# A change to a kernel

A Trainium2 kernel in raw Bass. Each change is traced through the code before it is run; then its result is given, and at the end why.

## The inputs

The reference program's inputs, by name, type and shape:

~~~text
x: float32 [32, 56, 256]
ctx_2048: float32 [32, 1500, 256]
mask_BxS2_bf1: bool [32, 1500]
mask_Bx1xSxS2_ff0: float32 [32, 1, 56, 1500]
L0_xattn_ln1_w: float32 [256]
L0_xattn_ln1_b: float32 [256]
L0_xattn_q_w: float32 [256, 256]
L0_xattn_q_b: float32 [256]
L0_xattn_k_w: float32 [256, 256]
L0_xattn_k_b: float32 [256]
L0_xattn_v_w: float32 [256, 256]
L0_xattn_v_b: float32 [256]
L0_xattn_cproj_w: float32 [256, 256]
L0_xattn_cproj_b: float32 [256]
L0_xattn_ln2_w: float32 [256]
L0_xattn_ln2_b: float32 [256]
L0_xattn_fc_w: float32 [256, 1024]
L0_xattn_fc_b: float32 [1024]
L0_xattn_proj_w: float32 [1024, 256]
L0_xattn_proj_b: float32 [256]
L1_xattn_Wq: float32 [256, 256]
L1_xattn_bq: float32 [256]
L1_xattn_Wk: float32 [256, 64]
L1_xattn_bk: float32 [64]
L1_xattn_Wv: float32 [256, 64]
L1_xattn_bv: float32 [64]
L1_xattn_Wo: float32 [256, 256]
L1_xattn_bo: float32 [256]
L1_xattn_gamma: float32 [256]
L1_xattn_beta: float32 [256]
~~~

## The kernel

This version passes the check below. Parts that the changes do not touch are left out, as marked.

~~~python
from contextlib import ExitStack
import numpy as np
import concourse.bass as bass
from concourse import mybir
F32 = mybir.dt.float32
BF16 = mybir.dt.bfloat16
U8 = mybir.dt.uint8
ALU = mybir.AluOpType
ACT = mybir.ActivationFunctionType
AX = mybir.AxisListType
B, LQ, D, LK = 32, 56, 256, 1500
TOK = B * LQ
# ... lines 13 to 18 left out
COLS = HU * LQ
SLOTS = NKT
# ... lines 21 to 24 left out
NMX = 3
STACK_DMAS = 9
SUB = 2 * LQ
CHUNK = 4 * SUB
NCHUNK = TOK // CHUNK
class Layer:
    def __init__(self, n, heads, kv_heads, eps):
        self.n, self.heads, self.kv, self.eps = n, heads, kv_heads, eps
        self.hd = D // heads
        self.ub = heads // HU
        self.upi = 2 * self.ub
        self.nu = B * self.ub
        self.hk = HU * kv_heads // heads
        self.m_row = 97 if n == 0 else 104
        self.kvd = kv_heads * self.hd
        self.second = 64 if n == 0 else LQ
        self.krows = min(128, self.kvd)
        self.scale = float(self.hd) ** -0.5
        if n == 0:
            self.events = {0: "V", 1: "V", 2: "V", 3: "m", 4: "V", 5: "V", 6: "K", 7: "V", 8: "K", 10: "K"}
        else:
            self.events = {3: "m", 5: "T", 8: "K"}
        self.npr = 3 if n == 0 else 4
        self.vt = NKT // self.ub
        self.v_copies = NKT if n == 0 else NCH
L0 = Layer(0, 16, 16, 1e-5)
L1 = Layer(1, 32, 8, 1e-6)
def wait(eng, sem, n, apart=False):
    if not isinstance(n, int):
        eng.wait_ge(sem, n)
        if apart:
            eng.nop(nofuse=True)
    elif n > 0:
        eng.wait_ge(sem, n)
def attention(nc, ly, q_stack, ctx_t, kmask, amask, wk, bk, wv, k_const, q_const, i2_d, ident_d, key_dram, o_t):
    P = f"a{ly.n}_"
    UB, UPI, NU, HD, HK, NPR = ly.ub, ly.upi, ly.nu, ly.hd, ly.hk, ly.npr
    NI = B // 2
    M = ly.m_row
    CR = 6 * HD
    VW = HD + 1
    OG = 2 if ly.n == 0 else 4
    VROW = ly.kv * VW
    first = ly.n == 0
    with ExitStack() as ctx:
        def sb(name, shape, dt):
            return ctx.enter_context(nc.sbuf_tensor(P + name, shape, dt))
        def pb(name, shape, dt=F32):
            return ctx.enter_context(nc.psum_tensor(P + name, shape, dt))
        def sem(name):
            return ctx.enter_context(nc.semaphore(P + name))
        stack_k = [sb(f"stack_k{i}", [128, HK, LKP], BF16) for i in range(4)]
        stack_q = [sb(f"stack_q{i}", [128, HU, LQ], BF16) for i in range(4)]
        ctxt = [sb(f"ctxt{i}", [128, KT, LK], F32) for i in range(2)]
        k32 = [sb(f"k32_{i}", [128, 4 * KP if first else LK], F32) for i in range(2)]
        k_rest = sb("k_rest", [128, 4 * KP if first else LK], F32)
        k_parts = [sb(f"k_parts{i}", [128, 3, LK], BF16) for i in range(2)]
        v_sb = [sb(f"v_sb{i}", [128, NKT, ly.kv, VW], F32) for i in range(2)]
        probs = [sb(f"probs{i}", [128, COLS], F32) for i in range(NPR)]
        ot_sb = [sb(f"ot_sb{i}", [128, OG, LQ], F32) for i in range(2)]
        w_sb = sb("w_sb", [128, KT, 2, ly.kvd], F32)
        bk_sb = sb("bk_sb", [128, 2], F32)
        ident = sb("ident", [128, 128], F32)
        identb = sb("identb", [128, 128], BF16)
        pair_max = [sb(f"pair_max{i}", [128, 4, NCH], F32) for i in range(2)]
        row_max = sb("row_max", [128, 4], F32)
        max_rest = sb("max_rest", [128, 4], F32)
        neg_parts = [sb(f"neg_parts{i}", [128, 4, 3], BF16) for i in range(2)]
        neg_rows = [sb(f"neg_rows{i}", [3, HU, LQ], BF16) for i in range(2)]
        if not first:
            v_t = [sb(f"v_t{i}", [128, LKP], F32) for i in range(2)]
        if first:
            kmask_sb = [sb(f"kmask{i}", [128, LK], U8) for i in range(2)]
            bias_row = [sb(f"bias_row{i}", [1, LK], BF16) for i in range(2)]
        else:
            mask_f = sb("mask_f", [128, LK], F32)
            mask_rest = sb("mask_rest", [128, LK], F32)
            mask_p = [sb(f"mask_p{i}", [128, LK], BF16) for i in range(2)]
            mask_p2 = [sb(f"mask_p2_{i}", [128, LK], BF16) for i in range(2)]
            mask_01 = [sb(f"mask_01_{i}", [128, LK], F32) for i in range(2)]
            stack_m = [sb(f"stack_m{i}", [128, LKP], BF16) for i in range(2)]
# ... lines 106 to 113 stand in the diff
        s_ctx = [sem(f"ctx_loaded{i}") for i in range(2)]
        s_kstore = [sem(f"key_parts_stored{i}") for i in range(2)]
        s_stack = [sem(f"stack_loaded{i}") for i in range(4)]
        s_neg = [sem(f"neg_rows_loaded{i}") for i in range(2)]
        s_ot = [sem(f"o_t_stored{i}") for i in range(2)]
        s_scored = sem("exp_tile_scored")
        s_exp = sem("exp_done")
        s_pv = sem("probs_used")
        s_otc = sem("o_t_copied")
        s_mxs = sem("max_tile_scored")
        s_mxd = sem("max_tile_reduced")
        s_rm = sem("row_max_steps")
        s_np = sem("neg_parts_done")
        s_pjf = sem("proj_bank_filled")
        s_vd = sem("value_tile_done")
        s_kd = sem("key_chunk_done")
        s_kp = sem("key_part_steps")
        s_vt = sem("value_chunk_copied")
        s_ng = sem("neg_rows_done")
        if first:
            s_bias = sem("bias_row_done")
        else:
            s_mf = sem("mask_loaded")
            s_ms = sem("mask_steps")
            s_m01 = sem("mask_01_done")
            s_m2 = sem("mask_p2_done")
            s_stm = sem("stack_m_loaded")
        def is_in(i, v, total=NU, per=UPI):
            return not isinstance(i, int) or 0 <= per * i + v < total
        def q(i, v, k):
            return (UPI // k) * i + v // k
        def keys_in(tile):
            return min(KP, LK - tile * KP)
        def chunk_len(n):
            return min(4 * KP, LK - 4 * KP * n)
        def chunk(n):
            return slice(4 * KP * n, 4 * KP * n + chunk_len(n))
        def pj_events(i, v, slot):
            found = []
            for e in ly.events.get(slot, ""):
                batch = v // UB
                if e == "m" and is_in(i, v + 1):
                    found.append(("m", 0))
                if e == "V" and is_in(i, batch + 1, B, 2):
                    n = [s for s in sorted(ly.events) if "V" in ly.events[s]].index(slot)
                    found.append(("V", (v % UB) * ly.vt + n))
                if e == "T" and v % UB < NCH and is_in(i, batch + 1, B, 2):
                    found.append(("T", v % UB))
                if e == "K" and is_in(i, batch + 2, B, 2):
                    if first:
                        found.append(("K", [s for s in sorted(ly.events) if "K" in ly.events[s]].index(slot)))
                    elif v % UB < NCH:
                        found.append(("K", v % UB))
            return found
        def all_events(i):
            return [(v, *e) for v in range(UPI) for s in range(SLOTS) for e in pj_events(i, v, s)]
# ... lines 170 to 175 stand in the diff
            with eng.Fori(1, NI - 2) as i:
                body(i)
            body(NI - 2)
            body(NI - 1)
        def stack_count(i, v):
            return 16 * STACK_DMAS * (q(i, v, 4) + 1)
        loads = [(w_sb[:, :, 0, :], wk.rearrange("(k p) n -> p k n", p=128)),
                 (w_sb[:, :, 1, :], wv.rearrange("(k p) n -> p k n", p=128)),
                 (bk_sb[0:ly.krows, 0:ly.kvd // ly.krows], bk[:]),
                 (ident[:], ident_d[:])]
        for s in range(4):
            loads.append((stack_k[s][128 - k_const.shape[0]:, :, 0:LK],
                          k_const.unsqueeze(1).to_broadcast([k_const.shape[0], HK, LK])))
# ... lines 189 to 195 stand in the diff
            eng.wait_ge(s_init, MEMSETS)
# ... lines 197 to 211 stand in the diff
                    if is_in(i, v + 3):
                        w = v + 3
                        s = w % 4
                        wb = w // UB
                        wait(sp, s_scored, SLOTS * (UPI * i + w - 3), apart=True)
                        if first:
                            wait(sp, s_kstore[w % 2], 16 * (q(i, w, 2) + 1), apart=True)
                            wait(sp, s_bias, 2 * i + wb + 1, apart=True)
                            sp.dma_start(stack_k[s][96:97, :, 0:LK],
                                         bias_row[wb % 2][:].unsqueeze(1).to_broadcast([1, HK, LK])
                                         ).then_inc(s_stack[s], 16)
                            src_k = key_dram[w % 4]
                        else:
                            wait(sp, s_kstore[wb % 2], 16 * (i + wb // 2 + 1), apart=True)
                            wait(sp, s_m2, 2 * i + wb + 1, apart=True)
                            sp.dma_start(stack_k[s][CR:CR + LQ, :, 0:LK],
                                         mask_p2[wb % 2][0:LQ, :].unsqueeze(1).to_broadcast([LQ, HK, LK])
                                         ).then_inc(s_stack[s], 16)
                            src_k = key_dram[wb % 2, (w % UB) * HK * HD:(w % UB + 1) * HK * HD]
                        src_k = src_k.rearrange("(d h) p n -> d p h n", d=HD)
                        col = (2 * i + wb) * LQ
                        for r in range(6):
                            sp.dma_start(stack_k[s][r * HD:(r + 1) * HD, :, 0:LK],
                                         src_k[:, K_PART[r]]).then_inc(s_stack[s], 16)
                        sp.dma_start(stack_q[s][0:CR, :, :],
                                     q_stack[w % UB, :, :, bass.ds(col, LQ)]).then_inc(s_stack[s], 16)
                        sp.dma_start(stack_q[s][M:M + 3, :, :],
                                     q_const[q_const.shape[0] - 3:, :].rearrange("p (h q) -> p h q", h=HU)).then_inc(s_stack[s], 16)
                    if is_in(i, v + 1):
                        w = v + 1
                        wait(sp, s_ng, UPI * i + w + 1, apart=True)
                        sp.dma_start(stack_q[w % 4][M:M + 3, :, :], neg_rows[w % 2][:]).then_inc(s_neg[w % 2], 16)
                    if not first and v % UB == 0 and is_in(i, b + 2, B, 2):
                        n = 2 * i + b + 2
                        wait(sp, s_m01, n, apart=True)
                        for h in range(2):
                            sp.dma_start(mask_f[h * LQ:(h + 1) * LQ, :], amask[n]).then_inc(s_mf, 16)
                    if not first and v % UB == 0 and is_in(i, b + 1, B, 2):
                        n = 2 * i + b + 1
                        wait(sp, s_m2, n + 1, apart=True)
                        wait(sp, s_scored, SLOTS * UB * (n - 1), apart=True)
                        for h in range(2):
                            sp.dma_start(stack_m[(b + 1) % 2][h * LQ:(h + 1) * LQ, 0:LK],
                                         mask_p[h][h * LQ:(h + 1) * LQ, :]).then_inc(s_stm, 16)
                    if v % UB == UB - 1 and is_in(i, b + 3, B, 2):
                        n = 2 * i + b + 3
                        if first:
                            wait(sp, s_vd, NKT * (n - 1), apart=True)
                        else:
                            wait(sp, s_kd, NCH * (n - 1), apart=True)
                            wait(sp, s_vt, NCH * (n - 1), apart=True)
                        load_ctx(n, (b + 1) % 2)
                    if first and is_in(i, v + 4):
                        w = v + 4
                        wait(sp, s_kp, KSTEPS * (UPI * i + w + 1), apart=True)
                        wait(sp, s_stack[w % 4], stack_count(i, w - 4), apart=True)
                        sp.dma_start(key_dram[w % 4], k_parts[w % 2][:]).then_inc(s_kstore[w % 2], 16)
            iterations(sp, body)
            for p in range(2):
                sp.wait_ge(s_ot[p], 16 * (NU // 2))
        @block.gpsimd
        def _(pool):
            for x in range(2):
                nc.gpsimd.memset(v_sb[x][:], 1.0).then_inc(s_init, 1)
            for x in range(4):
                nc.gpsimd.memset(stack_k[x][:, :, LK:LKP], 0.0).then_inc(s_init, 1)
            if not first:
                for t in (mask_f, mask_01[0], mask_01[1]):
                    nc.gpsimd.memset(t[:], 0.0).then_inc(s_init, 1)
                for x in range(2):
                    nc.gpsimd.memset(stack_m[x][:], 0.0).then_inc(s_init, 1)
                    nc.gpsimd.memset(v_t[x][:, LK:LKP], 0.0).then_inc(s_init, 1)
            ready(pool)
            def split_keys(i, w, x, n, slot, free):
                rows = ly.krows
                wait(pool, s_kd, NCH * (n + 1), apart=True)
                wait(pool, s_kstore[x], free, apart=True)
                src, rest, parts = k32[x][0:rows, :], k_rest[0:rows, :], k_parts[x][0:rows]
                nc.gpsimd.tensor_copy(parts[:, 0, :], src).then_inc(s_kp, 1)
                wait(pool, s_kp, 4 * n + 1, apart=True)
                nc.gpsimd.tensor_tensor(rest, src, parts[:, 0, :], ALU.subtract).then_inc(s_kp, 1)
                wait(pool, s_kp, 4 * n + 2, apart=True)
                nc.gpsimd.tensor_copy(parts[:, 1, :], rest).then_inc(s_kp, 1)
                wait(pool, s_kp, 4 * n + 3, apart=True)
                nc.gpsimd.tensor_tensor(parts[:, 2, :], rest, parts[:, 1, :], ALU.subtract).then_inc(s_kp, 1)
                wait(pool, s_kp, 4 * n + 4, apart=True)
                wait(pool, *slot, apart=True)
                return parts
            def body(i):
                for v in range(UPI):
                    b = v // UB
                    if not is_in(i, b + 2, B, 2):
                        continue
                    n = 2 * i + b + 2
                    if first:
                        if v % UB == 0:
                            wait(pool, s_ctx[b % 2], 32 * (i + b // 2 + 2), apart=True)
                            wait(pool, s_stack[(v + 1) % 4], stack_count(i, v + 1), apart=True)
                            nc.gpsimd.tensor_scalar(bias_row[b % 2][:], kmask_sb[b % 2][0:1, :], -1.0, BIG,
                                                    ALU.add, ALU.mult).then_inc(s_bias, 1)
                    elif v % UB == 0:
                        wait(pool, s_mf, 32 * (n + 1), apart=True)
                        wait(pool, s_stm, 32 * n, apart=True)
                        wait(pool, s_ms, 4 * n, apart=True)
                        nc.gpsimd.tensor_scalar(mask_f[:], mask_f[:], -BIG, None, ALU.max).then_inc(s_ms, 1)
                        wait(pool, s_ms, 4 * n + 1, apart=True)
                        nc.gpsimd.tensor_copy(mask_p[0][:], mask_f[:]).then_inc(s_ms, 1)
                        wait(pool, s_ms, 4 * n + 2, apart=True)
                        nc.gpsimd.tensor_tensor(mask_rest[:], mask_f[:], mask_p[0][:], ALU.subtract).then_inc(s_ms, 1)
                        wait(pool, s_ms, 4 * n + 3, apart=True)
                        nc.gpsimd.tensor_copy(mask_p[1][:], mask_rest[:]).then_inc(s_ms, 1)
                    elif v % UB == 1:
                        wait(pool, s_ms, 4 * n + 4, apart=True)
                        wait(pool, s_stack[(v + 2) % 4], stack_count(i, v + 2), apart=True)
                        nc.gpsimd.tensor_tensor(mask_p2[b % 2][:], mask_rest[:], mask_p[1][:],
                                                ALU.subtract).then_inc(s_m2, 1)
                    elif v % UB == 2:
                        parts = split_keys(i, v, b % 2, n, (s_stack[(v + 1) % 4], stack_count(i, v + 1)),
                                           16 * (i + b // 2 + 1))
                        pool.dma_start(key_dram[b % 2], parts).then_inc(s_kstore[b % 2], 16)
                    else:
                        wait(pool, s_m2, n + 1, apart=True)
                        wait(pool, s_mxd, SLOTS * UB * (n - 1), apart=True)
                        nc.gpsimd.tensor_tensor(mask_01[b % 2][:], mask_f[:], mask_p2[b % 2][:],
                                                ALU.subtract).then_inc(s_m01, 1)
            iterations(pool, body)
        @block.scalar
        def _(act):
            def drain_o(i, v):
                p = v % 2
# ... lines 342 to 353 stand in the diff
                                   pj[0:keys_in(n), 0:ly.kvd].rearrange("p (h d) -> p h d", d=HD)).then_inc(s_vd, 1)
                elif kind == "T":
                    nc.scalar.copy(v_sb[(b + 1) % 2][0:KP, 4 * n:4 * n + 4, :, 0:HD],
                                   pj[0:KP, 0:4 * ly.kvd].rearrange("p (t h d) -> p t h d", h=ly.kv, d=HD)).then_inc(s_vd, 1)
                else:
                    nc.scalar.copy(v_t[b % 2][64:128, chunk(n)], pj[64:128, 0:chunk_len(n)]).then_inc(s_vt, 1)
            def body(i):
                k = 0
                for v in range(UPI):
                    for slot in range(SLOTS):
                        if is_in(i, v):
                            t = SLOTS * (UPI * i + v) + slot
                            act.wait_ge(s_scored, t + 1)
                            wait(act, s_pv, t + 1 - NPR)
# ... lines 368 to 374 stand in the diff
                                bank_event(i, v, kind, n, k)
                            k += 1
            iterations(act, body)
# ... lines 378 to 391 stand in the diff
                        w, part = v + 4, k_parts[v % 2][:, :, chunk(n)]
                        key, rest = k32[0][:, 0:chunk_len(n)], k_rest[:, 0:chunk_len(n)]
                        done = KSTEPS * (UPI * i + w) + 4 * n
                        if n == 0:
                            wait(dve, s_kstore[w % 2], 16 * q(i, w, 2))
                        nc.vector.scalar_tensor_tensor(
                            out=key, in0=pj[:, 0:chunk_len(n)], scalar=bk_sb[:, w % UB:w % UB + 1],
                            in1=kmask_sb[b % 2][:, chunk(n)], op0=ALU.add, op1=ALU.mult).then_inc(s_kd, 1)
                        dve.wait_ge(s_kd, NCH * (UPI * i + w) + n + 1)
                        nc.vector.tensor_copy(part[:, 0], key).then_inc(s_kp, 1)
                        dve.wait_ge(s_kp, done + 1)
                        nc.vector.tensor_tensor(rest, key, part[:, 0], ALU.subtract).then_inc(s_kp, 1)
                        dve.wait_ge(s_kp, done + 2)
                        nc.vector.tensor_copy(part[:, 1], rest).then_inc(s_kp, 1)
                        dve.wait_ge(s_kp, done + 3)
                        nc.vector.tensor_tensor(part[:, 2], rest, part[:, 1], ALU.subtract).then_inc(s_kp, 1)
                    else:
                        if n == 0:
                            wait(dve, s_kp, 4 * (2 * i + b + 1))
                        r = ly.krows
                        nc.vector.tensor_scalar(k32[b % 2][0:r, chunk(n)], pj[0:r, 0:chunk_len(n)], bk_sb[0:r, 0:1],
                                                None, ALU.add).then_inc(s_kd, 1)
                else:
                    wait(dve, s_neg[(v + 1) % 2], 16 * q(i, v + 1, 2))
                    nc.vector.tensor_copy(
                        neg_rows[(v + 1) % 2][:].rearrange("p (a h) q -> p a h q", h=2),
                        pj[0:3, :].rearrange("p (a c) -> p a c", a=4)[:, :, 0:2 * ly.second].rearrange(
                            "p a (h q) -> p a h q", h=2)[:, :, :, 0:LQ]).then_inc(s_ng, 1)
            def body(i):
                k = 0
                for v in range(UPI):
                    for slot in range(SLOTS):
                        if is_in(i, v + 2):
                            w = v + 2
                            t = SLOTS * (UPI * i + w) + slot
                            pair, c = slot // NCH, slot % NCH
                            bank = mx[(SLOTS * w + slot) % NMX]
                            dst = pair_max[w % 2][:, pair, c:c + 1]
                            wait(dve, s_mxs, t + 1, apart=not first)
                            if first:
                                nc.vector.tensor_reduce(dst, bank[:, 0:CH], AX.X, ALU.max).then_inc(s_mxd, 1)
                            else:
                                wb = w // UB
                                if slot == 0 and w % UB == 0:
                                    wait(dve, s_m01, 2 * i + wb + 1, apart=True)
                                nc.vector.tensor_tensor_reduce(
                                    out=bank[:, 0:CH], in0=bank[:, 0:CH], in1=mask_01[wb % 2][:, c * CH:(c + 1) * CH],
                                    scale=1.0, scalar=-3.4028235e38, op0=ALU.add, op1=ALU.max,
                                    accum_out=dst).then_inc(s_mxd, 1)
                        for kind, n in pj_events(i, v, slot):
                            if kind in "mK":
                                bank_event(i, v, kind, n, k)
                            k += 1
                    if is_in(i, v + 2):
                        w = v + 2
                        g = 4 * (UPI * i + w)
                        parts = neg_parts[w % 2]
                        dve.wait_ge(s_mxd, SLOTS * (UPI * i + w + 1))
                        nc.vector.tensor_reduce(row_max[:], pair_max[w % 2][:], AX.X, ALU.max).then_inc(s_rm, 1)
                        dve.wait_ge(s_rm, g + 1)
                        wait(dve, s_ng, UPI * i + w - 1)
                        nc.vector.tensor_scalar(parts[:, :, 0], row_max[:], -1.0, None, ALU.mult).then_inc(s_rm, 1)
                        dve.wait_ge(s_rm, g + 2)
                        nc.vector.scalar_tensor_tensor(out=max_rest[:], in0=row_max[:], scalar=-1.0, in1=parts[:, :, 0],
                                                       op0=ALU.mult, op1=ALU.subtract).then_inc(s_rm, 1)
                        dve.wait_ge(s_rm, g + 3)
                        nc.vector.tensor_copy(parts[:, :, 1], max_rest[:]).then_inc(s_rm, 1)
                        dve.wait_ge(s_rm, g + 4)
                        nc.vector.tensor_tensor(parts[:, :, 2], max_rest[:], parts[:, :, 1],
                                                ALU.subtract).then_inc(s_np, 1)
            iterations(dve, body)
        @block.tensor
        def _(pe):
            ready(pe)
            pe.wait_ge(s_identb, 1)
            def exp_scores(i, v, slot):
                s, b = v % 4, v // UB
                k = SLOTS * v + slot
                bank = ex[k % 2]
                keys = slice(slot * KP, (slot + 1) * KP)
                if slot == 0:
                    pe.wait_ge(s_neg[v % 2], 16 * (q(i, v, 2) + 1))
                    if not first and v % UB == 0:
                        pe.wait_ge(s_stm, 32 * (2 * i + b + 1))
                wait(pe, s_exp, SLOTS * (UPI * i + v) + slot - 1)
                if first:
                    for h in range(HU):
                        mm = nc.tensor.matmul(bank[0:KP, h * LQ:(h + 1) * LQ], stack_k[s][:, h, keys],
                                              stack_q[s][:, h, :], start=True, stop=True, skip_group_check=True)
                else:
                    nc.tensor.matmul(bank[0:KP, 0:COLS], stack_m[b % 2][:, keys], i2[:], start=True, stop=False,
                                     skip_group_check=True)
                    for g in range(HK):
                        n = HU // HK
                        mm = nc.tensor.matmul(bank[0:KP, g * n * LQ:(g + 1) * n * LQ], stack_k[s][:, g, keys],
                                              stack_q[s][:, g * n:(g + 1) * n, :], start=False, stop=True,
                                              skip_group_check=True)
                mm.then_inc(s_scored, 1)
            def max_scores(i, w, slot):
                s = w % 4
                pair, c = slot // NCH, slot % NCH
                if slot == 0:
                    pe.wait_ge(s_stack[s], stack_count(i, w))
                wait(pe, s_mxd, SLOTS * (UPI * i + w) + slot + 1 - NMX)
                bank = mx[(SLOTS * w + slot) % NMX]
                keys = slice(c * CH, (c + 1) * CH)
                if first:
                    for h in range(2):
                        head = 2 * pair + h
                        mm = nc.tensor.matmul(bank[64 * h:64 * h + LQ, 0:CH], stack_q[s][:, head, :],
                                              stack_k[s][:, head, keys], start=True, stop=True,
                                              skip_group_check=True)
                else:
                    mm = nc.tensor.matmul(bank[0:2 * LQ, 0:CH], stack_q[s][:, 2 * pair:2 * pair + 2, :],
                                          stack_k[s][:, pair // 2, keys], start=True, stop=True)
                mm.then_inc(s_mxs, 1)
            def use_probs(i, v, slot):
# ... lines 509 to 518 stand in the diff
                if first:
                    for g in range(2):
                        for j in range(4):
                            head = 4 * g + j
                            mm = nc.tensor.matmul(bank[32 * j:32 * j + VW, g * LQ:(g + 1) * LQ],
                                                  v_sb[b % 2][0:rows, slot, (v % UB) * HU + head, :],
                                                  p[0:rows, head * LQ:(head + 1) * LQ],
                                                  start=(slot == 0 and g == 0), stop=(slot == SLOTS - 1),
                                                  skip_group_check=True)
                else:
                    for g in range(2):
                        j = 2 * (slot % 2) + g
                        mm = nc.tensor.matmul(bank[32 * j:32 * j + VW, 0:4 * LQ],
                                              v_sb[b % 2][0:rows, slot, 2 * (v % UB) + g, :],
                                              p[0:rows, g * 4 * LQ:(g + 1) * 4 * LQ],
# ... lines 534 to 545 stand in the diff
                    pe.wait_ge(s_vd, ly.v_copies * (2 * i + b + 1) + n + 1)
                elif kind == "K":
                    if not first:
                        pe.wait_ge(s_vt, NCH * (2 * i + b + 2) + n + 1)
                    pe.wait_ge(s_kd, NCH * (UPI * i + v + 4 if first else 2 * i + b + 2) + n + 1)
# ... lines 551 to 557 stand in the diff
                        mm = nc.tensor.matmul(pj[0:keys_in(n), 0:ly.kvd],
                                              ctxt[(b + 1) % 2][:, kt, n * KP:n * KP + keys_in(n)],
                                              w_sb[:, kt, 1, :], start=(kt == 0), stop=(kt == KT - 1))
                    mm.then_inc(s_pjf, 1)
                elif kind == "K":
                    if n == 0 and (not first or v % UB == 0):
                        pe.wait_ge(s_ctx[b % 2], (32 if first else 16) * (i + b // 2 + 2))
                    m = (v % UB) * 128 if first else 0
                    for kt in range(KT):
                        mm = nc.tensor.matmul(pj[:, 0:chunk_len(n)],
                                              w_sb[:, kt].rearrange("p a n -> p (a n)")[:, m:m + 128],
                                              ctxt[b % 2][:, kt, chunk(n)],
                                              start=(kt == 0), stop=(kt == KT - 1))
                    mm.then_inc(s_pjf, 1)
                elif kind == "T":
                    wait(pe, s_vt, NCH * (2 * i + b + 1) + n + 1, apart=True)
                    for t in range(4):
                        at = (4 * n + t) * KP
                        mm = nc.tensor.transpose(pj[0:KP, t * ly.kvd:(t + 1) * ly.kvd],
                                                 v_t[(b + 1) % 2][64:128, at:at + KP], ident[64:128, 64:128])
                    mm.then_inc(s_pjf, 1)
                else:
                    pe.wait_ge(s_np, UPI * i + v + 2)
                    for pair in range(4):
                        mm = nc.tensor.matmul(pj[0:3, pair * 128:(pair + 1) * 128], neg_parts[(v + 1) % 2][:, pair, :],
                                              identb[:], start=True, stop=True, skip_group_check=True)
                    mm.then_inc(s_pjf, 1)
            def body(i):
                k = 0
                for v in range(UPI):
                    for slot in range(SLOTS):
                        if is_in(i, v):
                            exp_scores(i, v, slot)
                        if is_in(i, v + 2):
                            max_scores(i, v + 2, slot)
                        for back in ((1,) if first else (2, 1) if slot % 2 == 0 else ()):
                            if slot > 0 and is_in(i, v):
                                use_probs(i, v, slot - back)
                            if slot == 0 and is_in(i, v - 1):
                                use_probs(i, v - 1, SLOTS - back)
                        for kind, n in pj_events(i, v, slot):
                            bank_event(i, v, kind, n, k)
                            k += 1
            iterations(pe, body)
            for back in ((1,) if first else (2, 1)):
                use_probs(NI - 1, UPI - 1, SLOTS - back)
class Chain:
    def __init__(self, eng, sem, per):
        self.eng, self.sem, self.per, self.n, self.i = eng, sem, per, 0, 0
    def begin(self, i):
        self.i, self.n = i, 0
    def add(self, ins):
        ins.then_inc(self.sem, 1)
        self.n += 1
    def sync(self, apart=False):
        wait(self.eng, self.sem, self.i * self.per + self.n, apart)
    def end(self):
        assert self.n == self.per, self.n
def iterations_of_two(eng, body):
    body(0)
    with eng.Fori(1, NCHUNK // 2) as i:
        body(i)
def row(v, n):
    return v.rearrange("(o n) -> o n", o=1).to_broadcast([128, n])
def on_rows(v):
    return v[0:SUB, :].unsqueeze(1).to_broadcast([SUB, 4, D])
def token_rows(t, c):
    return t[bass.ds(c * CHUNK, CHUNK), :].rearrange("(s p) d -> p s d", p=SUB)
def row_stats(nc, chain, x, eps, stats, aggr, inv_var):
    for s in range(4):
        chain.add(nc.vector.bn_stats(stats[0:SUB, s, :], x[0:SUB, s, :]))
    chain.sync(apart=True)
    for s in range(4):
        chain.add(nc.vector.bn_aggr(aggr[0:SUB, s, :], stats[0:SUB, s, :]))
    chain.sync()
    chain.add(nc.vector.tensor_scalar(inv_var[0:SUB, :], aggr[0:SUB, :, 1], eps, None, ALU.add))
    chain.sync()
    chain.add(nc.vector.reciprocal(inv_var[0:SUB, :], inv_var[0:SUB, :]))
    chain.sync()
def normalize(nc, chain, out, x, aggr, rstd):
# ... lines 638 to 651 left out
def columns_out(nc, chain, dst, banks, scale, bias):
    for kt in range(KT):
        src = banks[kt][:, 0:CHUNK]
        if scale is None:
            chain.add(nc.vector.tensor_scalar(dst[:, kt, :], src, bias[:, kt:kt + 1], None, ALU.add))
        else:
            chain.add(nc.vector.tensor_scalar(dst[:, kt, :], src, scale[:, kt:kt + 1], bias[:, kt:kt + 1],
                                              ALU.mult, ALU.add))
    chain.sync()
def add_rows(nc, chain, dst, banks, x):
    for r in range(2):
        chain.add(nc.vector.tensor_tensor(dst[0:SUB, 2 * r:2 * r + 2, :],
# ... lines 664 to 706 left out
def store_queries(sp, ly, q_stack, parts, c, s_out):
    rows = HU * ly.hd
    tiles = q_stack.rearrange("(m e) c h t -> e m c h t", e=128 // rows)
    for r in range(6):
        for e in range(128 // rows):
            dst = tiles[e, :, r * ly.hd:(r + 1) * ly.hd, :, bass.ds(c * CHUNK, CHUNK)]
            sp.dma_start(dst.rearrange("m d h t -> (d h) m t"),
                         parts[e * rows:(e + 1) * rows, Q_PART[r], :, :]).then_inc(s_out, 16)
def first_queries(nc, x_d, ln_w, ln_b, wq, bq, ident_d, q_stack):
    with ExitStack() as ctx:
# ... lines 717 to 730 left out
        banks = [[ctx.enter_context(nc.psum_tensor(f"q_b{x}_{k}", [128, 512], F32)) for k in range(4)] for x in range(2)]
# ... lines 732 to 736 left out
        loads = [(w[:], wq.rearrange("(k p) n -> p k n", p=128)), (lw[:], ln_w[:]), (lb[:], ln_b[:]),
# ... lines 738 to 741 left out
        def _(sp):
            for x in range(2):
                sp.dma_start(x_sb[x][0:SUB], token_rows(x_d, x)).then_inc(s_x[x], 16)
            for dst, src in loads:
                sp.dma_start(dst, src).then_inc(s_w, 16)
# ... lines 747 to 767 left out
        def _(dve):
            chain = Chain(dve, s_dve, 2 * 22)
            dve.wait_ge(s_w, 16 * len(loads))
# ... lines 771 to 792 left out
        def _(pe):
            pe.wait_ge(s_w, 16 * len(loads))
# ... lines 795 to 803 left out
def middle(nc, x_d, o_t, bv, wc, bc, ln_w, ln_b, wf, bf, wp, bp, wq1, bq1, ident_d, gather_d, hidden_d, q_stack):
    H, HD = L0.heads, L0.hd
    G = H // 4
    MF = INNER // 128
    with ExitStack() as ctx:
# ... lines 809 to 814 left out
        x_sb, ot_sb = two("x", [128, 4, D]), two("ot", [128, G, CHUNK])
# ... lines 816 to 829 left out
        banks = [[ctx.enter_context(nc.psum_tensor(f"m_b{x}_{k}", [128, 512], F32)) for k in range(4)] for x in range(2)]
# ... lines 831 to 841 left out
        loads = [(ident[:], ident_d[:]), (gather[:], gather_d[:]), (bc_sb[:], row(bc, D)), (bv_sb[:], bv[:]),
# ... lines 843 to 849 left out
        def _(sp):
            def load_sums(x, c):
                sp.dma_start(ot_sb[x][:], o_t[:, :, bass.ds(c * CHUNK, CHUNK)]).then_inc(s_in[x], 16)
# ... lines 853 to 866 left out
            for dst, src in loads:
                sp.dma_start(dst, src).then_inc(s_w, 16)
# ... lines 869 to 882 left out
        def _(act):
            act.wait_ge(s_w, 16 * len(loads))
# ... lines 885 to 894 left out
        def _(dve):
            chain = Chain(dve, s_dve, 2 * 40)
            dve.wait_ge(s_w, 16 * len(loads))
# ... lines 898 to 942 left out
        def _(pe):
            pe.wait_ge(s_w, 16 * len(loads))
            def body(i):
                for x in range(2):
                    wait(pe, s_q, 2 * i + x - 1, apart=True)
                    pe.wait_ge(s_in[x], 32 * i + 32)
                    gather_sums(nc, banks[x], ot_sb[x], gather).then_inc(s_tp, 1)
# ... lines 950 to 977 left out
def last(nc, hidden_d, o_t, bv, wo, bo, gamma, beta, ident_d, gather_d, out_d):
    H, HD = L1.heads, L1.hd
    G = H // 2
    with ExitStack() as ctx:
# ... lines 982 to 987 left out
        x_sb, ot_sb = two("x", [128, 4, D]), two("ot", [128, G, CHUNK])
# ... lines 989 to 996 left out
        banks = [[ctx.enter_context(nc.psum_tensor(f"l_b{x}_{k}", [128, 512], F32)) for k in range(4)] for x in range(2)]
# ... lines 998 to 1002 left out
        loads = [(ident[:], ident_d[:]), (gather[:], gather_d[:]), (bo_sb[:], row(bo, D)), (bv_sb[:], bv[:]),
# ... lines 1004 to 1006 left out
        def _(sp):
            def load_sums(x, c):
                sp.dma_start(ot_sb[x][:], o_t[:, :, bass.ds(c * CHUNK, CHUNK)]).then_inc(s_in[x], 16)
# ... lines 1010 to 1016 left out
            for dst, src in loads:
                sp.dma_start(dst, src).then_inc(s_w, 16)
# ... lines 1019 to 1041 left out
        def _(dve):
            chain = Chain(dve, s_dve, 2 * 29)
            dve.wait_ge(s_w, 16 * len(loads))
# ... lines 1045 to 1074 left out
        def _(pe):
            pe.wait_ge(s_w, 16 * len(loads))
            def body(i):
                for x in range(2):
                    wait(pe, s_hid, 2 * i + x - 1, apart=True)
                    pe.wait_ge(s_in[x], 32 * i + 32)
                    gather_sums(nc, banks[x], ot_sb[x], gather).then_inc(s_tp, 1)
# ... lines 1082 to 1088 left out
def build(nc, a, out):
    def scratch(name, shape, dt=F32):
        return nc.dram_tensor(name, shape, dt, kind="Internal").ap()
# ... lines 1092 to 1111 left out
def layouts(inputs, bf16):
# ... lines 1113 to 1131 left out
    a["amask"] = np.ascontiguousarray(inputs["mask_Bx1xSxS2_ff0"]).reshape(B, LQ, LK)
# ... lines 1133 to 1138 left out
    eye = np.tile(np.eye(LQ), (1, HU))
# ... lines 1140 to 1146 left out
    q1[0:LQ] = eye
    i2 = np.zeros((128, COLS))
    i2[0:LQ] = eye
    i2[LQ:2 * LQ] = eye
# ... lines 1151 to 1153 left out
def kernel(**inputs):
# ... lines 1155 to 1158 left out
    args = {n: nc.dram_tensor("in_" + n, v.shape, mybir.dt.from_np(v.dtype), kind="ExternalInput").ap()
            for n, v in arrays.items()}
    out = nc.dram_tensor("out_0", (TOK, D), F32, kind="ExternalOutput").ap()
    build(nc, args, out)
    r = _run(nc, [{"in_" + n: v for n, v in arrays.items()}], core_ids=[0])
    return r.results[0]["out_0"].reshape(B, LQ, D)
~~~

## The check

Each version is built for the chip and then run in the instruction-level simulator with its race detector on. The run must end, and the outputs must be finite and agree with the reference within bounds. A version can fail by a data race, a semaphore race, a deadlock, NaN or inf, wrong values, a read of memory that it has not written, or a refusal by the build. The simulator fills memory that was never written with NaN and refuses most reads of bytes that still belong to an earlier tile.

## Change 1, to the kernel above

~~~diff
--- before.py
+++ after.py
@@ -106,8 +106,8 @@
             i2 = sb("i2", [128, COLS], BF16)
         mx = [pb(f"mx{i}", [128, 512]) for i in range(NMX)]
         ex = [pb(f"ex{i}", [128, 512]) for i in range(2)]
-        pv = [pb(f"pv{i}", [128, 512]) for i in range(2)]
-        pj = pb("pj", [128, 512])
+        pv = pb("pv", [128, 512])
+        pjs = [pb(f"pj{i}", [128, 512]) for i in range(2)]
         s_const = sem("const_loaded")
         s_init = sem("init_done")
         s_identb = sem("identb_done")
@@ -170,6 +170,9 @@
         PJ_BEFORE, PJ_PER = len(all_events(-1)), len(all_events(0))
         def pj_base(i):
             return 0 if isinstance(i, int) and i < 0 else PJ_PER * i + PJ_BEFORE
+        def pj_bank(i, k):
+            assert PJ_PER % 2 == 0
+            return pjs[(k if isinstance(i, int) and i < 0 else PJ_BEFORE + k) % 2]
         def iterations(eng, body):
             body(-1)
             body(0)
@@ -189,7 +192,7 @@
             loads.append((stack_q[s][CR:, :, :], q_const.rearrange("p (h q) -> p h q", h=HU)))
         if not first:
             loads.append((i2[:], i2_d[:]))
-        MEMSETS = 11 if first else 18
+        MEMSETS = 10 if first else 17
         KSTEPS = 4 * NCH
         def ready(eng):
             eng.wait_ge(s_const, 16 * len(loads))
@@ -197,15 +200,15 @@
         block = ctx.enter_context(nc.Block())
         @block.sync
         def _(sp):
-            for dst, src in loads:
-                sp.dma_start(dst, src).then_inc(s_const, 16)
-            ready(sp)
             def load_ctx(n, x):
                 sp.dma_start(ctxt[x][:], ctx_t[n].rearrange("(k p) s -> p k s", p=128)).then_inc(s_ctx[x], 16)
                 if first:
                     sp.dma_start(kmask_sb[x][:], kmask[n].rearrange("(o s) -> o s", o=1).to_broadcast([128, LK])
                                  ).then_inc(s_ctx[x], 16)
             load_ctx(0, 0)
+            for dst, src in loads:
+                sp.dma_start(dst, src).then_inc(s_const, 16)
+            ready(sp)
             def body(i):
                 for v in range(UPI):
                     b = v // UB
@@ -342,12 +345,12 @@
                 b = v // UB
                 act.wait_ge(s_pv, SLOTS * (UPI * i + v + 1))
                 wait(act, s_ot[p], 16 * q(i, v, 2))
-                nc.scalar.copy(ot_sb[p][:], pv[p][:, 0:OG * LQ].rearrange("p (g q) -> p g q", g=OG)).then_inc(s_otc, 1)
+                nc.scalar.copy(ot_sb[p][:], pv[:, 0:OG * LQ].rearrange("p (g q) -> p g q", g=OG)).then_inc(s_otc, 1)
                 act.wait_ge(s_otc, UPI * i + v + 1)
                 g = OG * (v % UB)
                 act.dma_start(o_t[:, g:g + OG, bass.ds((2 * i + b) * LQ, LQ)], ot_sb[p][:]).then_inc(s_ot[p], 16)
             def bank_event(i, v, kind, n, k):
-                b = v // UB
+                b, pj = v // UB, pj_bank(i, k)
                 act.wait_ge(s_pjf, pj_base(i) + k + 1)
                 if kind == "V":
                     nc.scalar.copy(v_sb[(b + 1) % 2][0:keys_in(n), n, :, 0:HD],
@@ -368,7 +371,7 @@
                             n = SLOTS * v + slot
                             nc.scalar.activation(probs[n % NPR][0:KP, :], ex[n % 2][0:KP, 0:COLS],
                                                  ACT.Exp).then_inc(s_exp, 1)
-                        if slot == 2 and is_in(i, v) and is_in(i, v - 1):
+                        if slot == 0 and is_in(i, v) and is_in(i, v - 1):
                             drain_o(i, v - 1)
                         for kind, n in pj_events(i, v, slot):
                             if kind in "VT" or kind == "K" and not first:
@@ -378,14 +381,13 @@
             drain_o(NI - 1, UPI - 1)
         @block.vector
         def _(dve):
-            for x in range(2):
-                nc.vector.memset(pv[x][:], 0.0).then_inc(s_init, 1)
+            nc.vector.memset(pv[:], 0.0).then_inc(s_init, 1)
             for x in range(NMX):
                 nc.vector.memset(mx[x][:], 0.0).then_inc(s_init, 1)
             ready(dve)
             nc.vector.tensor_copy(identb[:], ident[:]).then_inc(s_identb, 1)
             def bank_event(i, v, kind, n, k):
-                b = v // UB
+                b, pj = v // UB, pj_bank(i, k)
                 dve.wait_ge(s_pjf, pj_base(i) + k + 1)
                 if kind == "K":
                     if first:
@@ -509,10 +511,10 @@
                 b = v // UB
                 k = SLOTS * v + slot
                 p = probs[k % NPR]
-                bank = pv[v % 2]
+                bank = pv
                 pe.wait_ge(s_exp, SLOTS * (UPI * i + v) + slot + 1)
                 if slot == 0:
-                    wait(pe, s_otc, UPI * i + v - 1)
+                    wait(pe, s_otc, UPI * i + v)
                     if v % UB == 0:
                         pe.wait_ge(s_vd, ly.v_copies * (2 * i + b + 1))
                 rows = keys_in(slot)
@@ -534,12 +536,12 @@
                                               start=(slot < 2), stop=(slot >= SLOTS - 2), skip_group_check=True)
                 mm.then_inc(s_pv, 1)
             def proj_free(i, k):
-                if k > 0:
-                    v, kind, n = all_events(i)[k - 1]
+                if k > 1:
+                    v, kind, n = all_events(i)[k - 2]
                 elif isinstance(i, int) and i < 0:
                     return
                 else:
-                    v, kind, n = all_events(i - 1 if isinstance(i, int) else i)[-1]
+                    v, kind, n = all_events(i - 1 if isinstance(i, int) else i)[k - 2]
                     v -= UPI
                 b = v // UB
                 if kind in "VT":
@@ -551,7 +553,7 @@
                 else:
                     pe.wait_ge(s_ng, UPI * i + v + 2)
             def bank_event(i, v, kind, n, k):
-                b = v // UB
+                b, pj = v // UB, pj_bank(i, k)
                 proj_free(i, k)
                 if kind == "V":
                     for kt in range(KT):
~~~

### Trace

**1. Hunks.**
- Allocation: `pv0`, `pv1` become one `pv`. `pj` becomes `pjs[0..1]`.
- `pj_bank(i, k)` selects the projection bank by event parity.
- `MEMSETS` goes from 11/18 to 10/17.
- Sync: `load_ctx(0, 0)` (writes `ctxt[0]`, `kmask_sb[0]`, increments `s_ctx[0]`) moves ahead of the constants and `ready(sp)`.
- `drain_o` reads `pv`, and its call moves from slot 2 to slot 0.
- Scalar, vector and tensor `bank_event` take `pj` from `pj_bank`.
- Vector: one `pv` memset.
- `use_probs`: `bank = pv`, and the `s_otc` wait rises from `UPI*i+v-1` to `UPI*i+v`.
- `proj_free` looks back two events, not one.

**2. PSUM space and names.** Before: 3 `mx` + 2 `ex` + 2 `pv` + 1 `pj` = 8 banks. After: 3+2+1+2 = 8. Each tile is [128,512] fp32, exactly 2 KiB, so it fits. All three printed uses of `pj` bind it locally through `b, pj = ...`, and `pv[p]` is gone from `drain_o`. No undefined name appears in the printed lines.

**3. Memset counts.** Layer 0: pool does 2 `v_sb` + 4 `stack_k` = 6, vector does 1 `pv` + 3 `mx` = 4, total 10. Layer 1 adds 3 masks and 2×2 for `stack_m` and `v_t`: 17. Both match `MEMSETS`. Had the count stayed at 18, `ready` would hang; it did not.

**4. Moved load.** Does anything overwrite or read `ctxt[0]` too early? No memset and no entry of `loads` targets `ctxt` or `kmask_sb`. The matmul reader passes `ready(pe)` and then `pe.wait_ge(s_ctx[b % 2], ...)`: for i=-1, b=0 this is 32*(−1+0+2)=32, the two DMAs of the moved call. Pool waits for the same 32. The vector engine reads `kmask_sb` after `s_pjf`, which follows that wait. `loads` was already issued at the block's opening with no wait, so the move gives sync no new class of early write. `s_ctx` and `s_const` are separate, so completion order between the DMAs does not matter.

**5. Event counts and parity.** The printed relations give 12 slots, NCH 3 (12 slots over four pairs) and HU 8 (14336 tokens aside, `q1`/`COLS` and layer 0's two groups of four heads agree). Layer 0 has UPI 4: each v has 6 V, 1 m, 3 K, so PJ_PER = 40. At i=-1: m only for v=3 (1), V for v=2,3 (12), K for all (12): PJ_BEFORE = 25. Layer 1 has UPI 8: 8 m + 6 T + 6 K = 20; at i=-1 it is 1+3+6 = 10. Both PJ_PER are even, so the assertion holds and a symbolic i does not alter parity.
At the seam of layer 0, i=-1 k=24 uses bank 0, and i=0 k=0 uses bank 25%2=1. Banks alternate. Between i=0 and i=1, k=39 uses bank 0 and k=0 uses bank 1.

**6. Does `proj_free` name the last user of the same bank?** For k>1 it is entry k−2. For k=0 it is `[-2]`, for k=1 `[-1]` of the previous iteration. At i=0, k=0 that is entry 23 of i=-1, bank 1, correct. At i=-1, k=0 and 1 return, each bank being fresh. The loop's first trip looks back on a full i=0; i=14 is full because batches 30 and 31 are in range; i=15 looks back on 14. The short list at i=15 drops only later entries (K, V of batch 32, last m), and all engines count k through the same `pj_events`.
`v -= UPI` keeps the thresholds: in layer 1 an m at v=7 becomes v=−1, wait `s_ng` ≥ 8i+1, which is the count after 8(i−1)+7+2. Layer 1's K waits for both `s_vt` and `s_kd`, covering both drain engines.

**7. Do two drain engines collide?** Scalar may drain event k while vector drains k+1, but these are now different banks. Within layer 1's K event scalar reads partitions 64:128 and vector 0:64, disjoint quadrants. The Trainium skill's PSUM page says different quadrants of one bank may be accessed together. No conflict is present.

**8. Orders the single bank used to give.** `kmask_sb` is reloaded after `s_vd >= NKT*(n-1)`. Vector reads it in K events of batch n−2, during body batch n−4, while the V events of n−2 run one batch later. Their later matmuls wait through `proj_free` on K drains past that read, so `s_vd` still carries the order. `ctxt` reads are by the tensor engine, whose matmuls complete in program order. `v_sb[(b+1)%2]` is written after `s_pjf` of a matmul placed behind the last `use_probs` of batch b−1. `neg_parts` still has its `s_ng` wait. `v_t` has `s_vt` before transposes, and the overwriting K follows them in tensor order. In layer 1, `k32` keeps its `s_kp` wait.

**9. Wait combinations.** T1 in layer 1 now looks back to K0: waits `s_vt`, `s_kd`, then `s_vt` with `apart=True`. The old m after K had `s_vt`, `s_kd`, `s_np`, also three. No larger run appears.

**10. Single `pv`: overwrite or deadlock?** Layer 0, unit v: tensor slot 0 issues exp scores, max scores, `use_probs(v-1, 11)`. Scalar slot 0 does exp t=12v, requiring `s_pv` ≥ 12v−2, already met by slot 9; then drain waits `s_pv` ≥ 12v, met by that slot-0 use. Tensor slot 1 needs `s_exp` ≥ 12v for scores, then `use_probs(v,0)` waits `s_otc` ≥ v, supplied by the drain. For v=1: 12 uses, one drain, threshold 1.
With the old slot-2 drain a cycle would exist: exp of slot 2 needs the score of slot 2, behind slot 1's `use_probs`. The moved call removes it.
Layer 1: slot 0 uses (v−1,10) and (v−1,11), scalar exp needs 12v−3, drain needs 12v, and `use_probs(v,0)` comes at slot 2. It progresses. At v=0 of a later trip, `drain_o(i,-1)` has p=1, store count 2i−1 in layer 0, consistent. First trip skips it; the final drain follows the final uses.

**11. Does the earlier drain tie in sync or vector?** Tensor slot 0 `max_scores(v+2,0)` needs stack DMAs issued in sync body v−1, before its `load_ctx` wait; these need scores up to 12(v−1) and key parts produced in body v−2. Vector's `s_mxd` needs earlier slots. None needs drain v−1.

**12. Accumulation in the reused bank.** Layer 0 starts with slot 0, g=0 in each quadrant j; g=1 then finds clear bits and overwrites. Layer 1 starts each quadrant at slot<2. By the Trainium skill's PSUM page a starting matmul clears bank × quadrant bits, so old sums are not added. Rows past VW keep the memset values; every `pj` read covers columns just written.

**13. Weighing.** No fault found. The riskiest access is the first write of unit v into the shared `pv`, closed by `wait(pe, s_otc, UPI * i + v)` together with the drain at slot 0. Second is bank reuse in `pjs`, closed by the k−2 look-back and even PJ_PER. Unprinted lines leave a small residue. The version is expected to pass.

Verdict before the run: it passes the check (chance of passing: 93 in 100).

### Result

The version passed the check.

## Why change 1 passed

A near version failed with a data race:

~~~text
PsumBankConflict: PSUM bank conflict (core 0): Activation READ(a0_pv) and the earlier PE WRITE(a0_pv) both use PSUM bank 5, partitions 0-31, and nothing orders them: the earlier instruction is PE instruction #433 and engine Activation is only synchronized with PE instructions through #426.
Prior Instruction I-3816 :  PE Matmult out=[dt.float32@a0_pv_set+312:[[512, 17], [1, 56]]] in=[dt.float32@a0_probs1_set+224:[[448, 128], [1, 56]], dt.float32@a0_v_sb0_set+476:[[3264, 128], [1, 17]]] start_tensor_calc=False stop_tensor_calc=False tile_size=(128, 32) tile_position=(0, 0) 
[cut]
~~~

From that version to this one:

~~~diff
--- before.py
+++ after.py
@@ -107,6 +107,5 @@
         mx = [pb(f"mx{i}", [128, 512]) for i in range(NMX)]
         ex = [pb(f"ex{i}", [128, 512]) for i in range(2)]
-        pv_bank = pb("pv", [128, 2, 256])
-        pv = [pv_bank[:, i] for i in range(2)]
+        pv = pb("pv", [128, 512])
         pjs = [pb(f"pj{i}", [128, 512]) for i in range(2)]
         s_const = sem("const_loaded")
@@ -347,5 +346,5 @@
                 act.wait_ge(s_pv, SLOTS * (UPI * i + v + 1))
                 wait(act, s_ot[p], 16 * q(i, v, 2))
-                nc.scalar.copy(ot_sb[p][:], pv[p][:, 0:OG * LQ].rearrange("p (g q) -> p g q", g=OG)).then_inc(s_otc, 1)
+                nc.scalar.copy(ot_sb[p][:], pv[:, 0:OG * LQ].rearrange("p (g q) -> p g q", g=OG)).then_inc(s_otc, 1)
                 act.wait_ge(s_otc, UPI * i + v + 1)
                 g = OG * (v % UB)
@@ -373,5 +372,5 @@
                             nc.scalar.activation(probs[n % NPR][0:KP, :], ex[n % 2][0:KP, 0:COLS],
                                                  ACT.Exp).then_inc(s_exp, 1)
-                        if slot == 2 and is_in(i, v) and is_in(i, v - 1):
+                        if slot == 0 and is_in(i, v) and is_in(i, v - 1):
                             drain_o(i, v - 1)
                         for kind, n in pj_events(i, v, slot):
@@ -383,5 +382,5 @@
         @block.vector
         def _(dve):
-            nc.vector.memset(pv_bank[:], 0.0).then_inc(s_init, 1)
+            nc.vector.memset(pv[:], 0.0).then_inc(s_init, 1)
             for x in range(NMX):
                 nc.vector.memset(mx[x][:], 0.0).then_inc(s_init, 1)
@@ -513,8 +512,8 @@
                 k = SLOTS * v + slot
                 p = probs[k % NPR]
-                bank = pv[v % 2]
+                bank = pv
                 pe.wait_ge(s_exp, SLOTS * (UPI * i + v) + slot + 1)
                 if slot == 0:
-                    wait(pe, s_otc, UPI * i + v - 1)
+                    wait(pe, s_otc, UPI * i + v)
                     if v % UB == 0:
                         pe.wait_ge(s_vd, ly.v_copies * (2 * i + b + 1))
~~~

The riskiest point is the accumulator. One `pv` bank now serves every unit, so the tensor engine could start unit v while the scalar engine still copies out unit v-1. Two lines prevent that. `wait(pe, s_otc, UPI * i + v)` holds the first write until v drains are done. The drain in turn waits for `s_pv` at `SLOTS * (UPI * i + v + 1)`.

The near version kept two halves of one bank and waited only for `UPI * i + v - 1`. Its blamed write starts at 312 = 256 + 56, the odd half with g=1. The `v_sb0` offset 476 = 28 x 17 gives slot 1, head 12, so an odd v. The message names no unit for the read; it is likely the drain of the preceding even unit. The columns are disjoint, yet the message counts bank 5, partitions 0-31. The Trainium skill's PSUM page gives the same rule: two engines must be ordered per bank and quadrant, not per address.

The stronger wait needs the earlier drain. In layer 0 a slot-2 drain would follow an exp whose score stands behind `use_probs(v, 0)`, which waits for that drain (not run). At `slot == 0` the drain needs the use of slot 11 of v-1, issued before that wait. For `pjs`, 40 and 20 events per trip keep parity, and `k - 2` names the bank's last user.

On a chip. No chip run of this version is shown, and a pass in the simulator leaves that open.

The trace in hindsight. The forecast was right. Step 10 decided it: threshold 1 for v=1, and the drain reachable at slot 0; steps 5 and 6 covered the projection banks.

Step 5 is false in "14336 tokens aside": `TOK = B * LQ` is 32 x 56 = 1792. Its event counts 40, 25, 20 and 10 recount correctly.

Step 6 is false in "drops only later entries". At i=15 in layer 0 all 12 K events go, the first at v=0 slot 6, before the surviving V at slot 7; 12 V and 3 m remain. The look-back stays right because every engine counts the same shortened list.

The run settles the doubt about unprinted lines for the simulator's check only. The values of NKT and HU were inferred, and the message's row step 3264 = 12 x 16 x 17 confirms 12 slots.

To carry over. When PSUM buffers are merged into one bank and share a quadrant, check that the first write waits for the drain of the immediately preceding unit, even if the columns are disjoint. Then check that this drain can run before anything queued behind that wait.
